# A change to a kernel

A Trainium2 kernel in raw Bass. Each change is traced through the code before it is run; then its result is given, and at the end why.

## The inputs

From the reference program:

~~~python
kernel_name = 'mk_prb_d2_jaxref_r8_6b1a92'
~~~

The reference program's inputs, by name, type and shape:

~~~text
L0_attn_hidden_states: float32 [2, 1024, 256]
L0_attn_W_qkvz: float32 [256, 12288]
L0_attn_W_ba: float32 [256, 64]
L0_attn_conv_w: float32 [8192, 4]
L0_attn_dt_bias: float32 [32]
L0_attn_A_log: float32 [32]
L0_attn_norm_w: float32 [128]
L0_attn_W_out: float32 [4096, 256]
L0_ffn_W_r: float32 [8, 256]
L0_ffn_b_r: float32 [8]
L0_ffn_W1: float32 [1024, 256]
L0_ffn_b1: float32 [1024]
L0_ffn_W2: float32 [256, 1024]
L0_ffn_b2: float32 [256]
L0_ffn_A1: float32 [8, 8, 256]
L0_ffn_B1: float32 [8, 1024, 8]
L0_ffn_A2: float32 [8, 8, 1024]
L0_ffn_B2: float32 [8, 256, 8]
L1_attn_Wq: float32 [16, 256]
L1_attn_Wk: float32 [16, 256]
L1_attn_Wog: float32 [256, 256]
L1_attn_Wig: float32 [256, 256]
L1_attn_Wo: float32 [256, 256]
L1_attn_g_norm_w: float32 [256]
L1_ffn_w_gate: float32 [256, 1024]
L1_ffn_w_up: float32 [256, 1024]
L1_ffn_w_down: float32 [1024, 256]
~~~

## The kernel

This version passes the check below. Parts that the changes do not touch are left out, as marked.

~~~python
from contextlib import ExitStack
from itertools import product
import concourse.bass as bass
from concourse import mybir
ACT = mybir.ActivationFunctionType
ALU = mybir.AluOpType
AX = mybir.AxisListType
F32 = mybir.dt.float32
F32R = mybir.dt.float32r
BF16 = mybir.dt.bfloat16
I32 = mybir.dt.int32
H = 256
TOK = 1024
NCH = 8
EXPLN = "natural_log_exp_and_others"
# ... lines 16 to 23 left out
def names(kind, *index):
    return [(kind, *i) for i in product(*(x if isinstance(x, (range, list)) else (x,) for x in index))]
# ... lines 26 to 35 left out
        self.bufs, self.last = list(bufs), [None] * len(bufs)
        self.in_turn, self.uses, self.taken = in_turn, 0, 0
    def use(self, emptied_by, urgent=False):
        self.uses += 1
        return Use(self, emptied_by, self.uses - 1, urgent)
# ... lines 41 to 44 left out
class Queues:
# ... lines 46 to 49 left out
    def add(self, engine, name, waits, cost, emit, takes=(), table=None, step=1, lat=None):
# ... lines 51 to 55 left out
        op.waits = list(waits) + self.start
# ... lines 57 to 60 left out
    def pe(self, name, waits, cost, emit, takes=()):
        self.add("tensor", name, waits, cost, emit, takes)
    def act(self, name, waits, cost, emit, table=None, takes=()):
        self.add("scalar", name, waits, cost, emit, takes, table)
    def dve(self, name, waits, cost, emit, takes=()):
        self.add("vector", name, waits, cost, emit, takes)
    def pool(self, name, waits, cost, emit, takes=()):
        self.add("gpsimd", name, waits, cost, emit, takes)
    def dma(self, name, waits, nbytes, out, src, takes=()):
        self.add("sync", name, waits, 650, lambda e: e.dma_start(out() if callable(out) else out, src() if callable(src) else src), takes, step=16, lat=2000 + nbytes / 180)
    def emptied(self, use):
        if use is None:
            return 0.0
        last = 0.0
        for name in use.emptied_by:
# ... lines 76 to 78 left out
            last = max(last, op.end + op.lat)
        return last
    def rank(self):
# ... lines 82 to 87 left out
        last = [op for op in self.list if not left[op.name]]
# ... lines 89 to 95 left out
    def order(self):
# ... lines 97 to 104 left out
        free = dict.fromkeys(engines, 0.0)
# ... lines 106 to 124 left out
        while left:
# ... lines 126 to 153 left out
            for use in op.takes:
                banks = use.banks
                i = min(range(len(banks.bufs)), key=lambda i: self.emptied(banks.last[i]))
                if banks.last[i] is not None:
                    op.waits += banks.last[i].emptied_by
# ... lines 159 to 207 left out
def act_cost(n, psum, pointers=0):
    return 0.833 * n + (50 if psum else 93) + 93 * pointers
def dve_cost(n, pointers=0, fast=False):
    return (0.52 if fast else 1.04) * n + 66 + 62 * pointers
def pool_cost(n, two=False):
    return (2.1 if two else 1.8) * n + 200
# ... lines 214 to 216 left out
    return pe.matmul(out, wl, xh, start=False, stop=stop)
class Consts:
    pass
# ... lines 220 to 228 stand in the diff
    k.nega = sb("nega", [32, 1], F32)
# ... lines 230 to 246 stand in the diff
        q.dve((pre + "_vec:st", g, c), loaded + xn_free, 340, lambda e, c=c: e.bn_stats(small[:, c, 0:6], x[:, c, :]))
        q.dve((pre + "_vec:ag", g, c), [(pre + "_vec:st", g, c)], 80, lambda e, c=c: e.bn_aggr(small[:, c, 6:8], small[:, c, 0:6]))
    cs = slice(chunks[0], chunks[-1] + 1)
    q.act((pre + "_act:ln", g), names(pre + "_vec:ag", g, chunks) + [("c_cols",)], 120,
          lambda e: e.activation(small[:, cs, 0], small[:, cs, 7], ACT.Ln, bias=k.eps5), EXPLN)
    q.act((pre + "_act:rs", g), [(pre + "_act:ln", g)], 120, lambda e: e.activation(small[:, cs, 0], small[:, cs, 0], ACT.Exp, scale=-0.5), EXPLN)
    for c in chunks:
        q.dve((pre + "_vec:xn", g, c), [(pre + "_act:rs", g)], dve_cost(256, 2, True), lambda e, c=c: e.tensor_scalar(
            xn[:, c, :], x[:, c, :], small[:, c, 6:7], small[:, c, 0:1], op0=ALU.subtract, op1=ALU.mult))
def transposed_parts(q, k, key, x, xh, xl, chunks, dst0, banks, xt_free):
    pre, g = key
    n = 128 * len(chunks)
    dst = slice(dst0, dst0 + n)
    for t in range(2):
        bank = banks.use([(pre + "_vec:xl", g, t)])
        def tr(e, t=t, bank=bank):
            for i, c in enumerate(chunks):
                ins = e.transpose(bank[:, 128 * i:128 * (i + 1)], x[:, c, 128 * t:128 * (t + 1)], k.ident[:, :])
            return ins
        q.pe((pre + "_mm:xt", g, t), names(pre + "_vec:xn", g, chunks) + [("c_id",)] + xt_free, 108 * len(chunks), tr, [bank])
        q.act((pre + "_act:xh", g, t), [(pre + "_mm:xt", g, t)], act_cost(n, True),
              lambda e, t=t, bank=bank: e.activation(xh[:, t, dst], bank[:, 0:n], ACT.Copy))
        q.dve((pre + "_vec:xl", g, t), [(pre + "_act:xh", g, t)], dve_cost(n),
              lambda e, t=t, bank=bank: e.tensor_tensor(xl[:, t, dst], bank[:, 0:n], xh[:, t, dst].bitcast(F32), op=ALU.subtract))
R2, R3, R4, R8 = range(2), range(3), range(4), range(8)
SZS, XOS, WSTGS, ES, JUNKS, WQS, KQS = 2, 2, 3, 4, 2, 6, 4
EARLY = 6
AHEAD = 20000
TILE = ((1, 0), (1, 1), (0, 0), (0, 1), (2, 0), (3, 0), (2, 1), (3, 1))
class Delta:
    def __init__(self, q, k, sb, ps, dram):
        self.q, self.k, self.dram = q, k, dram
        self.XH, self.XL = sb("XH", [128, 2, TOK], F32R), sb("XL", [128, 2, TOK], F32R)
        self.WSTG = Banks([sb(f"WSTG{i}", [128, 256], F32) for i in range(WSTGS)])
        self.WQ = [(sb(f"WQH{i}", [128, 2, 128], F32R), sb(f"WQL{i}", [128, 2, 128], F32R)) for i in range(WQS)]
        self.WBH, self.WBL = sb("WBH", [128, 2, 64], F32R), sb("WBL", [128, 2, 64], F32R)
        self.KQ = [sb(f"KQ{i}", [128, 2, 2, 512], F32) for i in R2]
        self.V = [sb("V0", [128, 4, 4, 128], F32)]
        self.NTF, self.TB = sb("NT", [128, 1056], F32), sb("TB", [128, 32, 64], F32)
        self.NT = self.NTF[:, 0:1024].rearrange("p (i j) -> p i j", j=32)
# ... lines 287 to 298 stand in the diff
        self.PJ = self.M = Banks(ps[0:4])
        self.late = ps[4:8]
        q.pool(("zero",), [], 250, lambda e: e.memset(self.HALO[:, :, :], 0.0))
    def place(self, sb, freed):
        self.freed = freed
        self.M.more(self.late, freed)
        self.ACC = sb("ACC", [128, NCH, H], F32)
        self.WZ = (sb("WZH", [128, 2, 2, 256], F32R), sb("WZL", [128, 2, 2, 256], F32R))
# ... lines 307 to 313 stand in the diff
        self.R, self.U, self.A = (sb(n, [128, 4, 128], F32) for n in "RUA")
        self.SZ = [sb(f"SZ{i}", [128, 4, 128], F32) for i in range(SZS)]
        self.XO = [sb(f"XO{i}", [128, 4, 128], F32) for i in range(XOS)]
        self.XT = sb("XT", [128, 4, 128], F32)
    def split(self, name, key, src, hi, lo, free, part=None):
# ... lines 319 to 322 left out
        q.dma(("wld:" + name, *key), [], 131072, full, src, [stg])
        q.pool((name + "_hi", *key), [("wld:" + name, *key)] + free, 1030,
               lambda e: e.tensor_scalar(hi, shaped(), 1.0, None, op0=ALU.mult))
        q.pool((name + "_lo", *key), [(name + "_hi", *key)] + free, 690,
               lambda e: e.tensor_tensor(lo, shaped(), hi.bitcast(F32), op=ALU.subtract))
    def load_qkv(self, n, tiles):
        for t in tiles:
            which, hk = TILE[t]
# ... lines 331 to 334 left out
    def load_z(self, n):
        w = self.WZ
        for hk in R2:
            for t in R2:
                cols = slice(128 * t, 128 * (t + 1))
                self.split("wz", (n, hk, t), self.dram["wq"][2 * (n % 8) + hk, 4 + t], w[0][:, hk, :, cols], w[1][:, hk, :, cols],
                           names("z", n - 1, R8) if n else self.freed)
    def load_wo(self, n):
        self.q.dma(("wo", n), names("out", n - 1, R8) if n else self.freed, 1 << 19, self.WO[:, :, :],
                   self.dram["wo"][4 * (n % 8):4 * (n % 8) + 4].rearrange("s p d -> p s d"))
    def load_gate_weights(self):
        self.split("wb", (), self.dram["wba"], self.WBH[:, :, :], self.WBL[:, :, :], [], 128)
    def tokens(self, b, g):
        q, k = self.q, self.k
        last = 8 * b - 1
        scratch = names("b64", last, R2, R2) + names("b32", last, R2) if b else []
        X = self.TB[:, :, :].rearrange("p u c -> p (u c)").rearrange("p (c d) -> p c d", c=NCH)
        chunks = range(4 * g, 4 * g + 4)
        key = ("tok", (b, g))
        q.dma((f"ld_x{g}", b), scratch, 1 << 19, X[:, 4 * g:4 * g + 4, :],
              self.dram["x"][b].rearrange("(c p) d -> p c d", p=128)[:, 4 * g:4 * g + 4, :])
        layernorm(q, k, key, X, X, self.LN, chunks, [(f"ld_x{g}", b)], [])
# ... lines 357 to 363 stand in the diff
        ex, l1 = (mine[row, 8 * i:8 * i + 8, :].rearrange("p a b -> p (a b)") for i in R2)
        rows, half = (slice(64 * g + i, 64 * g + i + 32) for i in (0, 32))
        GB = mine[:, 0:8, :].rearrange("p u c -> p (u c)")
        cols = slice(512 * g, 512 * (g + 1))
        consumed = names("tok_mm:xt", (b, g), R2)
        bank = self.PJ.use([("ga_t", b, g), ("ga_b", b, g)])
# ... lines 370 to 374 left out
        q.act(("ga_t", b, g), [("ba", b, g), ("c_cols",)] + scratch, 520, lambda e: e.activation(t, bank[0:32, :], ACT.Identity, bias=k.dtb))
        q.act(("ga_b", b, g), [("ba", b, g)] + consumed, 480, lambda e: e.activation(GB[half, :], bank[32:64, :], ACT.Exp, scale=-1.0), EXPLN)
        q.act(("ga_a", b, g), [("ga_t", b, g)] + consumed, 520, lambda e: e.activation(ex, t, ACT.Abs))
        q.act(("ga_e", b, g), [("ga_a", b, g)], 520, lambda e: e.activation(ex, ex, ACT.Exp, scale=-1.0), EXPLN)
        q.act(("ga_l", b, g), [("ga_e", b, g), ("c_cols",)], 520, lambda e: e.activation(l1, ex, ACT.Ln, bias=k.one[0:32, :]), EXPLN)
        q.dve(("gv", b, g, 0), [("ga_e", b, g)] + scratch, 350, lambda e: e.tensor_scalar(dd, ex, 1.0, 1.0, op0=ALU.add, op1=ALU.subtract))
        q.dve(("gv", b, g, 1), [("gv", b, g, 0)], 600, lambda e: e.tensor_tensor(dd, ex, dd, op=ALU.subtract))
        q.dve(("gv", b, g, 2), [("gv", b, g, 1), ("ga_l", b, g)], 600, lambda e: e.tensor_tensor(dd, l1, dd, op=ALU.add))
        q.dve(("gv", b, g, 3), [("gv", b, g, 2)], 650, lambda e: e.scalar_tensor_tensor(dd, t, 0.0, dd, op0=ALU.max, op1=ALU.add))
        q.dve(("gv", b, g, 4), [("gv", b, g, 3), ("c_nega",)], 400, lambda e: e.tensor_scalar(dd, dd, k.nega[:, :], None, op0=ALU.mult))
# ... lines 385 to 394 stand in the diff
                ins = e.transpose(bank2[:, 64 * c:64 * (c + 1)], GB[64 * g:64 * g + 64, 128 * c:128 * (c + 1)], k.ident[64 * g:64 * g + 64, 64 * g:64 * g + 64])
            return ins
# ... lines 397 to 407 stand in the diff
        bank = self.PJ.use([("tap", n, t, g)] + names("conv", n, t, g, R3) + ([] if g else [("tail", n, t)]), True)
        cols = slice(512 * g, 512 * (g + 1))
        def mm(e):
# ... lines 411 to 415 left out
        which, hk = TILE[t]
        h = 2 * (n % 8) + hk
        chan = (h, 16 + h, 32 + 2 * h, 33 + 2 * h)[which]
        cw = lambda i: k.cw[:, chan, i:i + 1]
        halo, over = self.HALO[:, t, 0:3], self.OVER[:, t]
        q.act(("tap", n, t, g), [("proj", n, t, g), ("c_cw",)], act_cost(512, True, 1), lambda e: e.activation(dst, bank[:, :], ACT.Copy, scale=cw(3)))
        if g == 0:
            q.act(("tail", n, t), [("proj", n, t, 0), ("zero",)] + ([("over", n - 1, t, 0)] if n else []), 53, lambda e: e.activation(halo, bank[:, 509:512], ACT.Copy))
# ... lines 424 to 430 left out
        for i in R3:
            after = [("conv", n, t, g, i - 1)] + ([("over_add", n, t)] if g and i == 1 else []) if i else [("tap", n, t, g)] + ([] if g else [("tail", n, t)])
            q.dve(("conv", n, t, g, i), after, 665, lambda e, i=i: e.scalar_tensor_tensor(dst[:, 3 - i:512], bank[:, 0:509 + i], cw(i), dst[:, 3 - i:512], op0=ALU.mult, op1=ALU.add))
        q.act(("silu", n, t, g), [("conv", n, t, g, 2)], act_cost(512, False), lambda e: e.activation(dst, dst, ACT.Silu), SILU)
    def kq_tile(self, n, t, g):
        q, k, par = self.q, self.k, n % 2
        which, hk = TILE[t]
        x = 1 - which
        kq = self.KQ[(2 * n + g) % KQS]
        if 2 * n + g >= KQS:
            m, mg = divmod(2 * n + g - KQS, 2)
            then = range(4 * mg, 4 * mg + 4)
# ... lines 443 to 449 stand in the diff
            for c in R4:
                ins = e.transpose(bank[:, 128 * c:128 * (c + 1)], kq[:, hk, x, 128 * c:128 * (c + 1)], k.ident[:, :])
            return ins
        dst = (self.SSQ if x else self.SSK)[par]
        old = ([("epsq", n - 2, g)] if x else [("klen", n - 2, g, 0)]) if n >= 2 else []
        q.pe(("kqt", n, t, g), [("silu", n, t, g)] + old, 432, tr, [bank])
        for c in R4:
            junk = self.JUNK.use([("sumsq", n, t, g, c)])
            q.act(("sumsq", n, t, g, c), [("kqt", n, t, g)], 251, lambda e, c=c, junk=junk: e.activation(
                junk[:, :], bank[:, 128 * c:128 * (c + 1)], ACT.Square, accum_out=dst[:, hk, 4 * g + c:4 * g + c + 1]), takes=[junk])
    def lengths(self, n, g):
# ... lines 461 to 467 stand in the diff
        q.act(("klen", n, g, 1), [("klen", n, g, 0)] + (names("vn", n - 2, R4, g) if old else []), 110,
              lambda e: e.activation(NK[:, :, cs], RK2[:, :, cs], ACT.Exp, scale=0.5), EXPLN)
        q.act(("klen", n, g, 2), [("klen", n, g, 1)], 110, lambda e: e.activation(RK2[:, :, cs], RK2[:, :, cs], ACT.Exp, scale=-1.0), EXPLN)
        bet = BET[:, cs, 4 * j:4 * j + 4].rearrange("p c (a v) -> p a v c", a=2)
        q.dve(("nb", n, g), [("klen", n, g, 2), ("bet", b, g, 1)] + (names("lp", n - 2, g, R4, R4) + names("nbw", n - 2, g, R2, R2) if old else []), 150,
              lambda e: e.tensor_tensor(NB[:, :, cs].rearrange("p (a v) c -> p a v c", a=2), bet,
                                        RK2[:, :, cs].unsqueeze(2).to_broadcast([128, 2, 2, 4]), op=ALU.mult))
        q.dve(("epsq", n, g), names("sumsq", n, range(2, 4), g, R4) + (names("var", n - 2, range(4 * g, 4 * g + 4)) if old else []), 120,
              lambda e: e.tensor_scalar(EPSQ[:, :, cs], SSQ[:, :, cs], 1e-6, 1.28e-4, op0=ALU.add, op1=ALU.mult))
# ... lines 477 to 509 stand in the diff
                slot_free = names("tr", n - 2, range(cs.start, cs.stop)) + names("pu", n - 2, range(cs.start, cs.stop)) if n >= 2 else self.freed * n
                if n == 8 and g:
                    slot_free = slot_free + [self.gated(7, c) for c in range(EARLY)]
                def kk(e, bank=bank, cp=cp, hk=hk):
                    for i in R2:
                        toks = slice(128 * (2 * cp + i), 128 * (2 * cp + i + 1))
                        ins = e.matmul(bank[:, 256 * i:256 * (i + 1)], kq[:, hk, 0, toks], kq[:, hk, :, toks], start=True, stop=True)
                    return ins
                q.pe(("kk", *u), [("silu", n, hk, g), ("silu", n, 2 + hk, g), ("nb", n, g)] + names("decay", *u, R2, R2) + slot_free, 860, kk, [bank])
                for i in R2:
                    c = 2 * cp + i
                    for v in R2:
                        s = 2 * hk + v
                        q.dve(("lp", n, g, c, s), [("kk", *u)], 400,
                              lambda e, bank=bank, i=i, c=c, s=s, v=v, E=E: e.scalar_tensor_tensor(
# ... lines 525 to 527 left out
    def values(self, n, g):
        q, k, par = self.q, self.k, n % 2
        V = self.V[(2 * n + g) % 2]
        for s in R4:
            t = 4 + s
            dst = V[:, s, :, :].rearrange("p c t -> p (c t)")
            cs = range(4 * g, 4 * g + 4)
            free = self.freed * g
            if n:
                free = names("r", n - 1, cs if g else cs[1:], R4) + ([] if g else [("r0", n - 1)]) + [("vt", n - 1, s, g)]
            self.conv_tile(n, t, g, dst, free)
            bank = self.M.use([("vn", n, s, g)], True)
            def tr(e, bank=bank, dst=dst):
                for c in R4:
                    ins = e.transpose(bank[:, 128 * c:128 * (c + 1)], dst[:, 128 * c:128 * (c + 1)], k.ident[:, :])
                return ins
            q.pe(("vt", n, s, g), [("silu", n, t, g), ("klen", n, g, 1)], 432, tr, [bank])
            nk = self.NK[par][:, s // 2, 4 * g:4 * (g + 1)].unsqueeze(2).to_broadcast([128, 4, 128])
            q.dve(("vn", n, s, g), [("vt", n, s, g)], 600, lambda e, bank=bank, dst=dst, nk=nk: e.tensor_tensor(
                dst.rearrange("p (c t) -> p c t", c=4), bank[:, :].rearrange("p (c t) -> p c t", c=4), nk, op=ALU.mult))
# ... lines 548 to 554 stand in the diff
        for z in R4:
            rows = slice(32 * z, 32 * (z + 1))
            src = LP[rows, :, :, :, 0, rows].rearrange("p g c s i -> p i g (c s)")
            q.dve(("inv_in", n, z), names("lp", n, R2, R4, R4) + nt_free, 1140, lambda e, rows=rows, src=src: e.transpose(NT[rows, :, :], src))
        q.pool(("inv_one", n), names("inv_in", n, R4), 100, lambda e: e.memset(self.NTF[:, 0:1024:33], 1.0))
        D = self.NTF[:, :].rearrange("p (k x) -> p k x", k=2)[:, :, 0:512].rearrange("p k (i j) -> p k i j", j=32)
        tmp = TB[:, :, :].rearrange("p u c -> p (u c)")
        last = ("inv_one", n)
        for i in range(2, 16):
            t = tmp[:, 0:2 * (i - 1) * i].rearrange("p (k c j) -> p k c j", k=2, j=i)
            q.dve(("inv_m", n, i), [last] + tb_free, dve_cost(2 * i * (i - 1)), lambda e, i=i, t=t: e.tensor_tensor(
                t, D[:, :, i, 0:i].unsqueeze(2).to_broadcast([128, 2, i - 1, i]), D[:, :, 0:i, 0:i - 1].rearrange("p k j c -> p k c j"), op=ALU.mult))
            q.dve(("inv_r", n, i), [("inv_m", n, i)], dve_cost(2 * i * (i - 1)), lambda e, i=i, t=t: e.tensor_reduce(
                D[:, :, i, 0:i - 1], t, axis=AX.X, op=ALU.add))
            last = ("inv_r", n, i)
# ... lines 570 to 586 left out
        for z in R4:
            rows = slice(32 * z, 32 * (z + 1))
# ... lines 589 to 595 left out
    def merge(self, n, g):
# ... lines 597 to 601 left out
        bank = self.M.use(names("a32e", n, g, R2))
        def a32(e, bank=bank):
# ... lines 604 to 611 left out
        bank = self.M.use(names("b32e", n, g, R3))
        def b32(e, bank=bank):
# ... lines 614 to 624 left out
        for h in R2:
# ... lines 626 to 632 left out
            q.act(("a64e", n, g, h), [("a64", n, g, h)], act_cost(512, True), lambda e, bank=bank, us=slice(u0 + 8 * h, u0 + 8 * h + 8): e.activation(
                TB[64:128, us, :], bank[64:128, :].rearrange("p (u c) -> p u c", c=64), ACT.Copy))
            bank = self.M.use([("b64e", n, g, h)])
# ... lines 636 to 639 left out
            q.pe(("b64", n, g, h), [("a64e", n, g, h)], 900, b64, [bank])
            q.act(("b64e", n, g, h), [("b64", n, g, h)], act_cost(512, True), lambda e, bank=bank, sl=sl: e.activation(
                lines[0:64, sl, 64:128], bank[0:64, :].rearrange("p (u c) -> p u c", c=64), ACT.Copy))
# ... lines 643 to 653 stand in the diff
        gam = lambda s: GAM[:, c, 4 * j + s:4 * j + s + 1]
        head = lambda t, s: t[:, 128 * s:128 * (s + 1)]
        state = [] if c == 0 else [("s0", n)] if c == 1 else names("s", n, c - 1, R4)
        before = (n, c - 1) if c else (n - 1, 7)
        silu = names("silu", n, R4, g)
        v = names("vn", n, R4, g)
        gates = [("gam", b, g)]
        if c < 7:
            turn = 7 * n + c
            KT = self.KT[turn % 2]
            bank = self.M.use(names("kte", n, c, R4))
            def ktr(e, bank=bank):
                for hk in R2:
                    ins = e.transpose(bank[:, 128 * hk:128 * (hk + 1)], kq[:, hk, 0, toks], k.ident[:, :])
# ... lines 668 to 687 left out
        bank = self.M.use([("u", n, c)])
# ... lines 689 to 694 left out
        if c:
# ... lines 696 to 701 left out
            q.pe(("qs", n, c), state + silu[2:4] + past, 860, qs, [bank])
            for s in R4:
                q.act(("a", n, c, s), [("qs", n, c)] + gates, 250,
                      lambda e, s=s, C3=bank: e.activation(A[:, s, :], head(C3, s), ACT.Copy, scale=gam(s)))
        if c < 7:
            bank = self.M.use(names("s", n, c, R4) if c else [("s0", n)])
            past = (n, c - 1) if c >= 2 else (n - 1, 7 - c)
            readers = [] if past[0] < 0 else [("ks", *past), ("qs", *past)] + (names("s", *past, R4) if past[1] < 7 else [])
            def ku(e, C1=bank):
                for s in R4:
                    ins = e.matmul(head(C1, s), KT[:, s, :], U[:, s, :], start=True, stop=True)
                return ins
            q.pe(("ku", n, c), [("u", n, c)] + names("kte", n, c, R4) + readers, 860, ku, [bank])
            if c == 0:
# ... lines 716 to 724 stand in the diff
                ins = e.matmul(head(C2, s), LP[:, g, cc, s, 1, :], U[:, s, :], start=True, stop=True)
            return ins
        q.pe(("pu", n, c), [("u", n, c)] + ([("qs", n, c)] if c else []) + names("lp", n, g, cc, R4), 860, pu, [bank])
        turn = 8 * n + c
        XO, SZ = self.XO[turn % XOS], self.gates_place(n, c)[0]
        free = [("ot", *divmod(turn - XOS, 8))] if turn >= XOS else []
        if c:
            q.dve(("xo", n, c), [("pu", n, c)] + names("a", n, c, R4) + free, 600, lambda e, C2=bank: e.tensor_tensor(flat(XO), C2[:, :], flat(A), op=ALU.add))
            q.pool(("xz", n, c), [("xo", n, c), ("sz", n, c)], 1250, lambda e: e.tensor_tensor(flat(XO), flat(XO), flat(SZ), op=ALU.mult))
        else:
            q.dve(("xo", n, 0), [("pu", n, 0), ("sz", n, 0)] + free, 600, lambda e, C2=bank: e.tensor_tensor(flat(XO), C2[:, :], flat(SZ), op=ALU.mult))
# ... lines 736 to 745 left out
    def gate_z(self, n, c):
        q, b = self.q, n // 8
        w = self.WZ
        SZ, free = self.gates_place(n, c)
        bank = self.PJ.use([("sz", n, c)])
        cols = slice(128 * c, 128 * (c + 1))
# ... lines 752 to 759 left out
    def output(self, n, c):
        q, k = self.q, self.k
        par, b = n % 2, n // 8
        turn = 8 * n + c
        XO, SS = self.XO[turn % XOS], self.SS[turn % XOS]
# ... lines 765 to 772 left out
        X, Y, T = SS[:, 1, :], SS[:, 2, :], SS[:, 3, :]
# ... lines 774 to 776 left out
        last = ("guess", n, c)
        for i in R3:
            steps = (lambda e: e.tensor_tensor(T, Y, Y, op=ALU.mult), lambda e: e.tensor_tensor(T, T, X, op=ALU.mult),
                     lambda e: e.tensor_scalar(T, T, -0.5, 1.5, op0=ALU.mult, op1=ALU.add), lambda e: e.tensor_tensor(Y, Y, T, op=ALU.mult))
            for m, f in enumerate(steps):
                q.pool(("newton", n, c, i, m), [last], 170, f)
                last = ("newton", n, c, i, m)
# ... lines 784 to 860 left out
def load_parts(q, group, name, src, nbytes, hi, raw, lo, after=()):
# ... lines 862 to 868 left out
def moe(q, k, nc, sb, F, Y, M, dram):
# ... lines 870 to 877 left out
    two = lambda n, *shape, dt=F32: [sb(f"{n}{i}", [128, *shape], dt) for i in R2]
# ... lines 879 to 897 left out
    for half in R2:
        rows = slice(64 * half, 64 * half + 64)
        q.act(("moe_act:hi", "b2r", half), [("moe_ld_b2r",)], 310, lambda e, rows=rows: e.activation(B2H[rows, :], b2raw, ACT.Copy))
    q.dve(("moe_vec:lo", "b2r"), names("moe_act:hi", "b2r", R2), dve_cost(256), lambda e: e.tensor_tensor(
        B2L, b2raw, B2H[64:128, :].bitcast(F32), op=ALU.subtract))
    for g in R8:
        b, quarter = divmod(g, 4)
        x, XN, XH, XL, LN, UL, P, T8, RANK, OH, OHW, W, ZS = (t[g % 2] for t in (X2, XN2, XH2, XL2, LN2, UL2, P2, T82, RANK2, OH2, OHW2, W2_, ZS2))
        before = lambda kind, *index: names(kind, g - 1, *index) if g else []
# ... lines 907 to 912 left out
        bank = M.use([("moe_act:ul", g)])
        def mm(e, bank=bank, XH=XH, XL=XL):
# ... lines 915 to 954 left out
        bank = M.use([("moe_vec:zl", g)])
        def tr(e, bank=bank):
# ... lines 957 to 965 left out
        for f in R8:
# ... lines 967 to 979 left out
            for i in R2:
# ... lines 981 to 991 left out
                free = before("moe_vec:z2", R2, i) + before("moe_vec:o", R2, i) if f == 0 else [("moe_mm:y", g, f - 1, i)]
                q.pe(("moe_mm:y", g, f, i), [("moe_vec:hl", g, f, i)] + free + parts("moe", "w2"), 820, mm2)
        for c in R2:
            cols = slice(128 * c, 128 * (c + 1))
            turn = 2 * g + c
            last = lambda kind, *index: names(kind, *divmod(turn - 1, 2), *index) if turn else []
# ... lines 998 to 1021 left out
def layer1(q, k, nc, sb, ps, dram):
# ... lines 1023 to 1031 left out
    X = [sb(f"LX{i}", [128, 4, 256], F32) for i in R3]
# ... lines 1033 to 1042 left out
    two = lambda n, *shape, dt=F32: [sb(f"{n}{i}", [128, *shape], dt) for i in R2]
# ... lines 1044 to 1048 left out
    S = [sb(f"LS{i}", [16, 256], F32) for i in range(2)]
# ... lines 1050 to 1056 left out
    CMP = sb("LCMP", [128, 6, 512], BF16)
# ... lines 1058 to 1063 left out
    def group(g):
# ... lines 1065 to 1068 left out
        before = lambda kind, *index: names(kind, g - 1, *index) if g else []
# ... lines 1070 to 1087 left out
        act = lambda what, waits, f: q.act(("l1_act:" + what, g), waits, 150, f, EXPLN)
# ... lines 1089 to 1099 left out
        bank = M.use(names("l1_act:ex", g, R4))
        gf = GF[:, :, :].rearrange("p c d -> p (c d)")
        def cums(e, bank=bank, gf=gf):
# ... lines 1103 to 1119 left out
        for c in R4:
# ... lines 1121 to 1137 left out
            for h in R2:
                n = 2 * (4 * g + c) + h
                old, new = S[n % 2], S[(n + 1) % 2]
                rows = slice(64 * h, 64 * h + 64)
# ... lines 1142 to 1193 left out
        for s in R2:
            ha = HA.use(low(g, s))
            part = 2 * g + s
            last = lambda kind, *index: names(kind, *divmod(part - 1, 2), *index) if part else []
# ... lines 1198 to 1213 left out
            cp = lambda n: CMP[:, n, :]
# ... lines 1215 to 1228 left out
        for c in R4:
            cols = slice(128 * c, 128 * (c + 1))
# ... lines 1231 to 1236 left out
            res = RES.use([(f"store_out{turn % 4}", g, c)])
            q.pe(("l1_mm:d", g, c), low(g, 0) + low(g, 1) + parts("l1", "wdown") + [("l1_vec:z", g, c)], 2600, mm, [ob, res])
            q.dve(("l1_vec:res", g, c), [("l1_mm:d", g, c), ("l1_vec:z", g, c)], 340, lambda e, ob=ob, c=c, x=x, res=res: e.tensor_tensor(res[:, :], x[:, c, :], ob[:, 0:256], op=ALU.add))
# ... lines 1240 to 1257 stand in the diff
        d.run(mid, mid)
    q.start = [("store_acc", 1)]
    with ExitStack() as mem:
        layer1(q, k, nc, lambda name, shape, dt: mem.enter_context(nc.sbuf_tensor(name, shape, dt)), ps, dram)
    q.emit()
    return q
def layout(inp):
    import numpy as np
    c = np.ascontiguousarray
    f32 = np.float32
    two = lambda w: c(w.reshape(2, 128, -1).transpose(1, 0, 2))
    w = inp["L0_attn_W_qkvz"].reshape(2, 128, 16, 6, 128).transpose(2, 3, 1, 0, 4)
    ba = inp["L0_attn_W_ba"].reshape(2, 128, 16, 4)
    wba = np.concatenate([ba[..., 2:].reshape(2, 128, 32), ba[..., :2].reshape(2, 128, 32)], 2).transpose(1, 0, 2)
# ... lines 1272 to 1282 stand in the diff
    w2 = np.concatenate([inp["L0_ffn_W2"].T, inp["L0_ffn_A2"].reshape(64, 1024).T], 1).reshape(8, 128, 320).transpose(1, 0, 2)
    rows = np.zeros((128, 344), f32)
    rows[:, 0:8] = inp["L0_ffn_b1"].reshape(8, 128).T
    rows[:, 8:16] = inp["L0_ffn_b_r"][None]
    rows[:, 16:272] = inp["L0_ffn_b2"][None]
    e = np.arange(8)
    rows[:, 272:336] = (e[None, :] < e[:, None]).reshape(1, 64)
    wqk = np.concatenate([inp["L1_attn_Wq"], inp["L1_attn_Wk"], inp["L1_attn_Wig"]], 0).T
    order = (4 * np.arange(256).reshape(2, 1, 128) + np.arange(4).reshape(1, 4, 1)).reshape(-1)
    l1c = np.zeros((128, 770), f32)
    t, i = np.arange(128)[:, None], np.arange(128)[None, :]
    same = t // 64 == i // 64
    tri = (same & (t <= i)).astype(f32)
    l1c[:, 0:128] = tri
    l1c[:, 128:256] = (same & (t % 64 < 32)) - tri
    l1c[:, 256:384] = tri - same
    l1c[:, 384:386] = np.arange(128)[:, None] // 64 == np.arange(2)[None, :]
    l1c[:, 386:642] = inp["L1_attn_g_norm_w"][None]
# ... lines 1301 to 1311 stand in the diff
    import concourse.bacc as _bacc
    from concourse import mybir as _mybir
    from concourse.bass_utils import run_bass_kernel_spmd as _run
# ... lines 1315 to 1317 left out
    for name in _INS:
        a = _np.ascontiguousarray(laid[name])
        arrays[f"in_{name}_dram"] = a
        args.append(nc.dram_tensor(f"in_{name}_dram", a.shape, _mybir.dt.from_np(a.dtype), kind="ExternalInput").ap())
    for i, (shape, dtype) in enumerate(_OUTS):
        args.append(nc.dram_tensor(f"out_{i}_dram", shape, _mybir.dt.from_np(_np.dtype(dtype)), kind="ExternalOutput").ap())
    two_layer_block(nc, *args)
    r = _run(nc, [arrays], core_ids=[0])
    return r.results[0]["out_0_dram"]
~~~

## The check

Each version is built for the chip and then run in the instruction-level simulator with its race detector on. The run must end, and the outputs must be finite and agree with the reference within bounds. A version can fail by a data race, a semaphore race, a deadlock, NaN or inf, wrong values, a read of memory that it has not written, or a refusal by the build. The simulator fills memory that was never written with NaN and refuses most reads of bytes that still belong to an earlier tile.

## Change 1, to the kernel above

~~~diff
--- before.py
+++ after.py
@@ -220,9 +220,6 @@
 def constants(sb):
     k = Consts()
     k.ident = sb("ident", [128, 128], F32)
-    k.identb = sb("identb", [128, 128], BF16)
-    k.maskb = sb("maskb", [128, 512], BF16)
-    k.sel = sb("sel", [128, 32], F32R)
     k.cols = sb("cols", [128, 16], F32)
     k.cw = sb("cw", [128, 64, 4], F32)
     k.scanmask = sb("scanmask", [128, 128], F32)
@@ -230,17 +227,13 @@
     k.eps5, k.eps6, k.one = k.cols[:, 0:1], k.cols[:, 1:2], k.cols[:, 2:3]
     k.alog, k.dtb, k.normw = k.cols[0:32, 3:4], k.cols[0:32, 4:5], k.cols[:, 5:6]
     return k
-def load_constants(q, k, tmp, dram):
+def load_constants(q, k, dram):
     q.dma(("c_id",), [], 65536, k.ident[:, :], dram["ident"])
     q.dma(("c_cols",), [], 8192, k.cols[:, :], dram["cols"])
-    q.dma(("c_tmp",), [], 278528, tmp, dram["masks"][:, 0:544])
-    q.dma(("c_scan",), [], 65536, k.scanmask[:, :], dram["masks"][:, 544:672])
+    q.dma(("c_scan",), [], 65536, k.scanmask[:, :], dram["scanmask"])
     q.dma(("c_cw",), [], 131072, k.cw[:, :, :], dram["cw"])
-    q.act(("c_act", 0), [("c_id",)], 200, lambda e: e.activation(k.identb[:, :], k.ident[:, :], ACT.Copy))
-    q.act(("c_act", 1), [("c_tmp",)], 500, lambda e: e.activation(k.maskb[:, :], tmp[:, 0:512], ACT.Copy))
-    q.act(("c_act", 2), [("c_tmp",)], 120, lambda e: e.activation(k.sel[:, :], tmp[:, 512:544], ACT.Copy))
-    q.act(("c_act", 3), [("c_cols",)], 100, lambda e: e.activation(k.nega[:, :], k.alog, ACT.Exp), EXPLN)
-    q.dve(("c_nega",), [("c_act", 3)], 100, lambda e: e.tensor_scalar(k.nega[:, :], k.nega[:, :], -1.0, None, op0=ALU.mult))
+    q.act(("c_exp",), [("c_cols",)], 100, lambda e: e.activation(k.nega[:, :], k.alog, ACT.Exp), EXPLN)
+    q.dve(("c_nega",), [("c_exp",)], 100, lambda e: e.tensor_scalar(k.nega[:, :], k.nega[:, :], -1.0, None, op0=ALU.mult))
 def layernorm(q, k, key, x, xn, small, chunks, loaded, xn_free):
     pre, g = key
     for c in chunks:
@@ -287,12 +280,11 @@
         self.HALO, self.OVER = sb("HALO", [128, 8, 5], F32), sb("OVER", [128, 8, 3, 3], F32)
         self.E = Banks([sb(f"E{i}", [128, 2, 2, 128], F32) for i in range(ES)])
         self.JUNK = Banks([sb(f"JUNK{i}", [128, 128], BF16) for i in range(JUNKS)])
-        self.G2 = sb("G2", [128, 512], F32R)
-        self.GATES = [tuple(sb(f"{n}0", [128, NCH, 32], F32) for n in ("NGC", "GAM", "BET"))]
+        self.GATES = [tuple(sb(f"{n}0", [128, NCH, 32], F32) for n in ("GAM", "BET", "EBC", "NGC"))]
         two = lambda n: [sb(f"{n}{i}", [128, 2, NCH], F32) for i in range(2)]
         self.SSK, self.SSQ, self.NK, self.RK2, self.EPSQ = (two(n) for n in ("SSK", "SSQ", "NK", "RK2", "EPSQ"))
         four = lambda n: [sb(f"{n}{i}", [128, 4, NCH], F32) for i in range(2)]
-        self.NB, self.NBW, self.EBC = (four(n) for n in ("NB", "NBW", "EBC"))
+        self.NB, self.NBW = (four(n) for n in ("NB", "NBW"))
         self.SS = [sb(f"SS{i}", [128, 4, 4], F32) for i in range(XOS)]
         self.LN = sb("LN", [128, NCH, 8], F32)
         self.LP = [sb(f"LP{i}", [128, 2, 4, 4, 2, 128], F32) for i in range(1)]
@@ -307,7 +299,7 @@
         self.WO = sb("WO", [128, 4, 256], F32)
         self.LP.append(sb("LP1", [128, 2, 4, 4, 2, 128], F32))
         self.KQ += [sb(f"KQ{i}", [128, 2, 2, 512], F32) for i in range(2, KQS)]
-        self.GATES.append(tuple(sb(f"{n}1", [128, NCH, 32], F32) for n in ("NGC", "GAM", "BET")))
+        self.GATES.append(tuple(sb(f"{n}1", [128, NCH, 32], F32) for n in ("GAM", "BET", "EBC", "NGC")))
         self.V.append(sb("V1", [128, 4, 4, 128], F32))
         self.KT = [sb(f"KT{i}", [128, 4, 128], F32) for i in range(2)]
         self.S = [sb(f"S{i}", [128, 4, 128], F32) for i in range(2)]
@@ -357,7 +349,7 @@
         old = names("proj", range(8 * b - 8, 8 * b), R8, g) + names("z", range(8 * b - 8, 8 * b), chunks) + [("ba", b - 1, g)] if b else []
         transposed_parts(q, k, key, X, self.XH, self.XL, chunks, 512 * g, self.PJ, old)
         xh = names("tok_act:xh", (b, g), R2) + names("tok_vec:xl", (b, g), R2)
-        NGC, GAM, BET = self.GATES[b]
+        GAM, BET, EBC, NGC = self.GATES[b]
         row = slice(64 * (1 - g), 64 * (1 - g) + 32)
         mine = self.TB[:, 16 * g:16 * g + 16, :]
         t, dd = (self.NT[row, 16 * i:16 * i + 16, :].rearrange("p a b -> p (a b)") for i in R2)
@@ -385,10 +377,7 @@
         for c in R4:
             q.dve(("scan", b, g, c), [("gv", b, g, 4), ("c_scan",)] + consumed, 330, lambda e, c=c: e.tensor_tensor_scan(
                 GB[rows, 128 * c:128 * (c + 1)], k.scanmask[row, :], dd[:, 128 * c:128 * (c + 1)], 0.0, op0=ALU.mult, op1=ALU.add))
-        old = names("gcb", range(8 * b - 8, 8 * b), g, R2, R2) if b else []
-        q.dve(("g_hi", b, g), names("scan", b, g, R4) + old, 350, lambda e: e.tensor_copy(self.G2[rows, :], GB[rows, :]))
-        q.dve(("g_lo", b, g), [("g_hi", b, g)] + old, 600, lambda e: e.tensor_tensor(
-            self.G2[half, :], GB[rows, :], self.G2[rows, :].bitcast(F32), op=ALU.subtract))
+        q.dma(("store_g", b, g), names("scan", b, g, R4), 65536, self.dram["decays"][b, :, cols], GB[rows, :])
         bank2 = self.PJ.use([("ngc", b, g), ("gam", b, g), ("bet", b, g, 0)])
         def tr64(e):
             for c in R4:
@@ -397,11 +386,15 @@
         q.pe(("gtr", b, g), names("scan", b, g, R4) + [("ga_b", b, g)], 240, tr64, [bank2])
         v = lambda: bank2[:, 0:256].rearrange("p (c h) -> p c h", c=4)
         cs = slice(4 * g, 4 * g + 4)
+        q.act(("gam", b, g), [("gtr", b, g)], act_cost(128, True), lambda e: e.activation(GAM[:, cs, :], v()[:, :, 0:32], ACT.Exp), EXPLN)
         q.act(("ngc", b, g), [("gtr", b, g)], act_cost(128, True), lambda e: e.activation(NGC[:, cs, :], v()[:, :, 0:32], ACT.Copy, scale=-1.0))
-        q.act(("gam", b, g), [("gtr", b, g)], act_cost(128, True), lambda e: e.activation(GAM[:, cs, :], v()[:, :, 0:32], ACT.Exp), EXPLN)
         q.dve(("bet", b, g, 0), [("gtr", b, g), ("ngc", b, g), ("gam", b, g)], 200, lambda e: e.tensor_scalar(
             BET[:, cs, :], v()[:, :, 32:64], 1.0, -1.0, op0=ALU.add, op1=ALU.mult))
         q.dve(("bet", b, g, 1), [("bet", b, g, 0)], 1150, lambda e: e.reciprocal(BET[:, cs, :], BET[:, cs, :]))
+        bank3 = self.PJ.use([("ebc", b, g)])
+        q.pe(("last", b, g), [("gam", b, g), ("c_id",)], 220, lambda e: e.matmul(
+            bank3[:, 0:128], k.ident[:, 127:128].to_broadcast([128, 128]), GAM[:, cs, :], start=True, stop=True), [bank3])
+        q.act(("ebc", b, g), [("last", b, g)], act_cost(128, True), lambda e: e.activation(EBC[:, cs, :].rearrange("p c h -> p (c h)"), bank3[:, 0:128], ACT.Copy))
     def conv_tile(self, n, t, g, dst, dst_free):
         q, k, b = self.q, self.k, n // 8
         w = self.WQ[(8 * n + t) % WQS]
@@ -443,7 +436,7 @@
             free = names("kk", m, mg, R2, R2) + names("kqt", m, R4, mg) + names("ktr", m, then[:3] if mg else then)
             free += names("ks", m, then if mg else then[1:]) + names("qs", m, then if mg else then[1:])
         else:
-            free = self.freed if n else names("c_act", range(1, 3))
+            free = self.freed if n else []
         self.conv_tile(n, t, g, kq[:, hk, x, :], free)
         bank = self.M.use(names("sumsq", n, t, g, R4), True)
         def tr(e):
@@ -461,7 +454,7 @@
         q, k, par, b, j = self.q, self.k, n % 2, n // 8, n % 8
         cs = slice(4 * g, 4 * (g + 1))
         SSK, SSQ, NK, RK2, EPSQ, NB = (x[par] for x in (self.SSK, self.SSQ, self.NK, self.RK2, self.EPSQ, self.NB))
-        BET = self.GATES[b][2]
+        BET = self.GATES[b][1]
         old = n >= 2
         q.act(("klen", n, g, 0), names("sumsq", n, R2, g, R4) + [("c_cols",)] + ([("nb", n - 2, g)] if old else []), 110,
               lambda e: e.activation(RK2[:, :, cs], SSK[:, :, cs], ACT.Ln, bias=k.eps6), EXPLN)
@@ -477,33 +470,25 @@
     def products(self, n, g):
         q, k, par, b, j = self.q, self.k, n % 2, n // 8, n % 8
         kq = self.KQ[(2 * n + g) % KQS]
-        NGC = self.GATES[b][0]
-        NB, NBW, EBC = self.NB[par], self.NBW[par], self.EBC[par]
+        NB, NBW = self.NB[par], self.NBW[par]
+        NGC = self.GATES[b][3]
         for cp in R2:
-            rows, cols = slice(64 * g, 64 * g + 64), slice(256 * cp, 256 * (cp + 1))
             for hk in R2:
                 u = (n, g, cp, hk)
                 cs = slice(4 * g + 2 * cp, 4 * g + 2 * cp + 2)
                 pair = range(2 * cp, 2 * cp + 2)
                 heads = range(2 * hk, 2 * hk + 2)
-                E = self.E.use(names("lp", n, g, pair, heads) + [("nbw", *u)])
-                bank = self.M.use(names("decay", *u, R2, R2) + [("ebc", *u)], True)
-                ebc_free = names("s", n - 2, range(max(1, cs.start), min(7, cs.stop)), R4) if n >= 2 else []
-                def gcb(e, bank=bank, rows=rows, cols=cols, hk=hk):
-                    for v in R2:
-                        head = 4 * j + 2 * hk + v
-                        e.matmul(bank[:, 256 * v:256 * (v + 1)], k.sel[rows, head:head + 1].to_broadcast([64, 128]), self.G2[rows, cols], start=v == 0, stop=False)
-                    return e.matmul(bank[:, :], k.identb[:, :], k.maskb[:, :], start=False, stop=True)
-                q.pe(("gcb", *u), [("g_hi", b, g), ("g_lo", b, g), ("ngc", b, g), ("c_act", 0), ("c_act", 1), ("c_act", 2)] + ebc_free, 430, gcb, [bank, E])
+                E = self.E.use(names("lp", n, g, pair, heads) + [("nbw", *u)], True)
+                head = 4 * j + 2 * hk
+                rows = self.dram["decays"][b, head:head + 2, 256 * (2 * g + cp):256 * (2 * g + cp + 1)]
+                rows = bass.AP(rows.tensor, rows.offset, [[0, 128], *rows.ap])
+                q.dma(("gld", *u), [("store_g", b, g)], 262144, lambda E=E: E[:, :, :, :].rearrange("p v c t -> p v (c t)"), rows, [E])
+                q.pool(("gmask", *u), [("gld", *u)], 640, lambda e, E=E: e.affine_select(
+                    E[:, :, :, :], E[:, :, :, :], [[0, 2], [0, 2], [1, 128]], ALU.is_ge, -1e30, base=0, channel_multiplier=-1))
                 for v in R2:
                     for c in R2:
-                        q.act(("decay", *u, v, c), [("gcb", *u)], 250,
-                              lambda e, bank=bank, v=v, c=c, E=E, cp=cp, head=4 * j + 2 * hk + v: e.activation(
-                                  E[:, v, c, :], bank[:, 256 * v + 128 * c:256 * v + 128 * (c + 1)], ACT.Exp,
-                                  bias=NGC[:, 4 * g + 2 * cp + c, head:head + 1]), EXPLN)
-                q.act(("ebc", *u), [("gcb", *u)], 60,
-                      lambda e, bank=bank, hk=hk, cs=cs: e.activation(
-                          EBC[:, 2 * hk:2 * hk + 2, cs], bank[:, :].rearrange("p (v c t) -> p v c t", v=2, c=2)[:, :, :, 127], ACT.Exp), EXPLN)
+                        q.act(("decay", *u, v, c), [("gmask", *u), ("ngc", b, g)], 295, lambda e, v=v, c=c, E=E, cs=cs, head=head: e.activation(
+                            E[:, v, c, :], E[:, v, c, :], ACT.Exp, bias=NGC[:, cs.start + c, head + v:head + v + 1]), EXPLN)
                 q.dve(("nbw", *u), names("decay", *u, R2, R2) + [("nb", n, g)] + (names("kte", n - 2, range(cs.start, min(7, cs.stop)), R4) if n >= 2 else []), 100,
                       lambda e, hk=hk, cs=cs, E=E: e.tensor_tensor(NBW[:, 2 * hk:2 * hk + 2, cs], NB[:, 2 * hk:2 * hk + 2, cs], E[:, :, :, 127], op=ALU.mult))
                 bank = self.M.use(names("lp", n, g, pair, heads))
@@ -548,7 +533,7 @@
     def inverse(self, n):
         q = self.q
         NT, TB, LP = self.NT, self.TB, self.LP[n % 2]
-        scratch = names("gtr", n // 8, R2) + names("g_lo", n // 8, R2)
+        scratch = names("gtr", n // 8, R2) + names("store_g", n // 8, R2)
         first = n in (0, 8)
         nt_free = scratch if first else names("b32", n - 1, R2) + names("inv_out", n - 1, R4) + names("inv_tb", n - 1, R2)
         tb_free = scratch if first else names("b64", n - 1, R2, R2)
@@ -643,11 +628,11 @@
     def chunk(self, n, c):
         q, k, b, j = self.q, self.k, n // 8, n % 8
         par, (g, cc) = n % 2, divmod(c, 4)
-        GAM = self.GATES[b][1]
+        GAM, EBC = self.GATES[b][0], self.GATES[b][2]
         LP = self.LP[n % 2]
         kq, V = self.KQ[(2 * n + g) % KQS], self.V[(2 * n + g) % 2]
         toks = slice(128 * cc, 128 * (cc + 1))
-        NBW, EBC = self.NBW[par], self.EBC[par]
+        NBW = self.NBW[par]
         old, new = self.S[c % 2], self.S[(c + 1) % 2]
         R, U, A = self.R, self.U, self.A
         flat = lambda t: t[:, :, :].rearrange("p s t -> p (s t)")
@@ -716,9 +701,8 @@
                 q.act(("s0", n), [("ku", n, 0)], act_cost(512, True), lambda e, C1=bank: e.activation(flat(new), C1[:, :], ACT.Copy))
             else:
                 for s in R4:
-                    u = (n, g, cc // 2, s // 2)
-                    q.dve(("s", n, c, s), [("ku", n, c), ("ebc", *u)] + state, 265, lambda e, s=s, C1=bank: e.scalar_tensor_tensor(
-                        new[:, s, :], old[:, s, :], EBC[:, s, c:c + 1], head(C1, s), op0=ALU.mult, op1=ALU.add))
+                    q.dve(("s", n, c, s), [("ku", n, c), ("ebc", b, g)] + state, 265, lambda e, s=s, C1=bank: e.scalar_tensor_tensor(
+                        new[:, s, :], old[:, s, :], EBC[:, c, 4 * j + s:4 * j + s + 1], head(C1, s), op0=ALU.mult, op1=ALU.add))
         bank = self.M.use([("xo", n, c)])
         def pu(e, C2=bank):
             for s in R4:
@@ -1240,18 +1224,19 @@
             q.dma((f"store_out{turn % 4}", g, c), [("l1_vec:res", g, c)], 131072, tokens(dram["out"], g)[:, c, :], lambda res=res: res[:, :])
     for g in R4:
         group(g)
-def two_layer_block(nc, x, wq, wba, cw, wo, cols, ident, masks, w1, a1, b1r, w2, b2r, rows, wqk, wog, woo, wgate, wup, wdown, l1c, out):
+def two_layer_block(nc, x, wq, wba, cw, wo, cols, ident, scanmask, w1, a1, b1r, w2, b2r, rows, wqk, wog, woo, wgate, wup, wdown, l1c, out):
     ctx = ExitStack()
     mid = nc.dram_tensor("mid", (2, TOK, H), F32, kind="Internal").ap()
+    decays = nc.dram_tensor("decays", (2, 32, TOK), F32, kind="Internal").ap()
     ps = [ctx.enter_context(nc.psum_tensor(f"ps{i}", [128, 512], F32)) for i in range(8)]
-    dram = dict(x=x, wq=wq, wba=wba, cw=cw, wo=wo, cols=cols, ident=ident, masks=masks, w1=w1, a1=a1, b1r=b1r, w2=w2, b2r=b2r,
-                rows=rows, wqk=wqk, wog=wog, woo=woo, wgate=wgate, wup=wup, wdown=wdown, l1c=l1c, out=out, mid=mid)
+    dram = dict(x=x, wq=wq, wba=wba, cw=cw, wo=wo, cols=cols, ident=ident, scanmask=scanmask, w1=w1, a1=a1, b1r=b1r, w2=w2, b2r=b2r,
+                rows=rows, wqk=wqk, wog=wog, woo=woo, wgate=wgate, wup=wup, wdown=wdown, l1c=l1c, out=out, mid=mid, decays=decays)
     q = Queues(nc, ctx)
     k = constants(lambda name, shape, dt: ctx.enter_context(nc.sbuf_tensor(name, shape, dt)))
     with ExitStack() as whole:
         sb = lambda name, shape, dt: whole.enter_context(nc.sbuf_tensor(name, shape, dt))
         d = Delta(q, k, sb, ps, dram)
-        load_constants(q, k, d.KQ[1][:, :, :, :].rearrange("p h x t -> p (h x t)")[:, 0:544], dram)
+        load_constants(q, k, dram)
         with ExitStack() as mem:
             stored = moe(q, k, nc, lambda name, shape, dt: mem.enter_context(nc.sbuf_tensor(name, shape, dt)), d.PJ, (ps[4:6], ps[6:8]), d.M, dram)
         d.place(sb, stored)
@@ -1272,11 +1257,7 @@
     cols = np.zeros((128, 16), f32)
     cols[:, 0], cols[:, 1], cols[:, 2] = 1e-5, 1e-6, 1.0
     cols[:32, 3], cols[:32, 4], cols[:, 5] = inp["L0_attn_A_log"], inp["L0_attn_dt_bias"], inp["L0_attn_norm_w"]
-    masks = np.zeros((128, 672), f32)
-    j, i = np.arange(128)[:, None], np.arange(512)[None, :] % 128
-    masks[:, :512] = np.where(i < j, -1e30, 0.0)
-    masks[:, 512:544] = np.arange(128)[:, None] % 32 == np.arange(32)[None, :]
-    masks[:, 544:] = np.arange(128)[None, :] > 0
+    scanmask = np.broadcast_to(np.arange(128)[None, :] > 0, (128, 128)).astype(f32)
     a1 = np.concatenate([inp["L0_ffn_A1"].reshape(64, 256), inp["L0_ffn_W_r"]], 0).T
     b1r = inp["L0_ffn_B1"].transpose(0, 2, 1).reshape(64, 1024)
     b2r = inp["L0_ffn_B2"].transpose(0, 2, 1).reshape(64, 256)
@@ -1301,11 +1282,11 @@
     l1c[:, 642:770] = -tri
     return dict(x=inp["L0_attn_hidden_states"], wq=c(w).reshape(16, 6, 128, 256), wba=c(wba).reshape(128, 128),
                 cw=c(inp["L0_attn_conv_w"].reshape(64, 128, 4).transpose(1, 0, 2)), wo=inp["L0_attn_W_out"].reshape(32, 128, 256),
-                cols=cols, ident=np.eye(128, dtype=f32), masks=masks, w1=two(inp["L0_ffn_W1"].T), a1=two(a1),
+                cols=cols, ident=np.eye(128, dtype=f32), scanmask=scanmask, w1=two(inp["L0_ffn_W1"].T), a1=two(a1),
                 b1r=np.concatenate([b1r, b1r], 0), w2=c(w2), b2r=b2r, rows=rows, wqk=two(wqk),
                 wog=two(inp["L1_attn_Wog"].T), woo=two(inp["L1_attn_Wo"].T), wgate=two(inp["L1_ffn_w_gate"][:, order]),
                 wup=two(inp["L1_ffn_w_up"][:, order]), wdown=c(inp["L1_ffn_w_down"][order].reshape(8, 128, 256).transpose(1, 0, 2)), l1c=l1c)
-_INS = ["x", "wq", "wba", "cw", "wo", "cols", "ident", "masks", "w1", "a1", "b1r", "w2", "b2r", "rows", "wqk", "wog", "woo", "wgate", "wup", "wdown", "l1c"]
+_INS = ["x", "wq", "wba", "cw", "wo", "cols", "ident", "scanmask", "w1", "a1", "b1r", "w2", "b2r", "rows", "wqk", "wog", "woo", "wgate", "wup", "wdown", "l1c"]
 _OUTS = [((2, 1024, 256), "float32")]
 def kernel(**inputs):
     import numpy as _np
~~~

### Trace

1. Hunks in the diff's order.
 - `constants`, `load_constants`: drop `identb`, `maskb`, `sel`, the `tmp` load into `KQ[1]` and `c_act` 0 to 2. `c_act` 3 becomes `c_exp`, and `scanmask` comes from its own input.
 - `Delta`: `G2` and the per-parity `EBC` go. `GATES` becomes GAM, BET, EBC, NGC, each [128, 8, 32].
 - `place`: the same tuple for batch 1.
 - `tokens`: new unpack order. `g_hi`/`g_lo` give way to DMA `store_g` into DRAM `decays`. `gam` and `ngc` swap. Matmul `last` and copy `ebc` are added on `bank3`.
 - `kq_tile`: the first wait list becomes empty.
 - `lengths`, `products`, `inverse`, `chunk`: gate indices change in all but `inverse`. `gcb` becomes DMA `gld`, then Pool `gmask`, then `decay` in place in E. `scratch` names `store_g`, and `s` reads the new EBC.
 - `two_layer_block`, `layout`, `_INS`: `masks` becomes `scanmask`, and `decays` (2, 32, 1024) is declared.

2. Space. Per partition, identb 256, maskb 1024, sel 128 and G2 2048 bytes go, and the old EBC pair (2 × 128 = 256) goes too. Each new EBC is 8·32·4 = 1024 bytes. During `moe` only the first exists, so the change is 1024 − 3712. After `place` it is 2048 − 3712. Both are below zero, so space cannot run out from this.

3. Constants. `c_nega` waits `("c_exp",)`, which writes `k.nega` after `c_cols`. The old mask load used `KQ[1]`; with it gone, `free = self.freed if n else []` leaves nothing to protect for n = 0. KQ0 and KQ1 are created in `__init__`, so no `freed` is needed there. `scanmask` is float32 [128, 128], 0 at column 0 and 1 elsewhere, the old columns 544 to 671. `_INS` and the parameter list both hold it eighth, so arguments line up. Whether an omitted line of `moe` or `layer1` names `k.identb` is not printed.

4. Is the stored row block the right one? `GB` is [128, 512] and `rows` is 64g to 64g+31. For g = 0 the DMA moves partitions 0 to 31 to `decays[0, :, 0:512]`; for g = 1 partitions 64 to 95 to columns 512 to 1023. Both sides are 32 × 512. It waits `names("scan", b, g, R4)`, all four writers of those columns. Neither side is PSUM.

5. Who overwrites GB while the store reads it? `ex` and `l1` use rows 64(1−g) of the same half of TB, so other partitions. `ga_b` writes `half`, 32 partitions further on. The first later writer of TB is `inv_m`, whose `tb_free` for n = 0 and 8 is `scratch`, now with `names("store_g", n // 8, R2)`. `ld_x` of batch 1 waits `b64` of n = 7, which follows that chain back to `inverse(0)`. Closed by the changed `scratch` line.

6. DRAM write then read. For n = 0, g = 0, cp = 0, hk = 0 the source is `decays[0, 0:2, 0:256]`, access [[1024, 2], [1, 256]], with [0, 128] put in front: 128 × 2 × 256. The target E [128, 2, 2, 128] viewed `p v (c t)` has the same shape. Middle trip n = 5, g = 1, cp = 0, hk = 1: head 22, columns 512 to 767. Last, n = 15, g = 1, cp = 1, hk = 1: head = 28 + 2 = 30, rows 30:32, columns 256·3 = 768 to 1023, in bounds. The Trainium skill's page "DMA: Bandwidth & Descriptors" says that a DMA reading what another wrote must wait for its completion semaphore; `[("store_g", b, g)]` on `gld` names that store. A repeated source is allowed there; only a repeated destination is the hazard.

7. Can the semaphores of these DMAs mix? That page also warns that two DMAs in flight on one semaphore can meet each other's waits. `store_g` for g = 0 and g = 1 may overlap, and up to four `gld` may be in flight. The passing names `ld_x{g}` and `store_out{turn % 4}` make this a real question, since `store_g` carries g only as an index. On the other side, `wld:` loads run over three WSTG slots with the slot absent from the name. How `Queues.add` and `emit` map names and slots to semaphores is in the lines left out, so this stays open and no failure follows from printed lines.

8. E's reuse. `self.E.use(names("lp", ...) + [("nbw", *u)], True)` is taken by `gld`, its first writer. Readers after `decay` are four `lp` and `nbw`, both listed. With ES = 4, the fifth `gld` waits for one slot's `lp` and `nbw`, through `op.waits += banks.last[i].emptied_by`. `gmask` waits `gld`; each `decay` waits `gmask` and `ngc`; `kk` waits all four. Every edge runs forward, and `kk` no longer needs `gcb`. The urgent flag's effect lies in omitted lines; no printed edge makes a cycle.

9. Mask and values. `affine_select` evaluates −p + t and keeps where it is ≥ 0, filling −1e30 where t < p. The old mask was −1e30 for `i < j`, the same triangle. GpSimd works on SBUF only here. Exp of −1e30 + NGC is 0, and where kept it is exp(g_t − g_p). The masking precedes Exp, so no large positive difference is exponentiated. `head + v` and `cs.start + c` equal the old bias indices 4j+2hk+v and 4g+2cp+c.

10. The matmul `last`. The stationary operand is column 127 of the identity repeated 128 times, so out[m, n] = GAM[127, n] for the 4 × 32 columns, 128 fp32 in one bank with `start=True`. GAM is finite, so zeros times it give no NaN. Both operands are F32 in SBUF, and `c_id` and `gam` are waited on. `ebc` copies the bank into EBC[:, cs, :] and is the bank's emptying operation. exp of the chunk's last cumulative value is what the old `ebc` took from `[:, :, :, 127]`. A collision on bank3 closes with `PJ.use([("ebc", b, g)])` and the wait on `last`; on bank2, `bet` still waits `ngc` and `gam`.

11. Readers of the gates. `lengths` takes index 1 = BET, `products` index 3 = NGC, `chunk` indices 0 and 2 = GAM and EBC. `s` for c = 1 reads EBC[:, 1, 4j+s] after `("ebc", b, 0)`; c = 4 and c = 6 wait for g = 1. Batch 1 has its own set, so no write meets batch 0's late readers. EBC1 lies in reused memory, but `ebc` follows `gam`, which follows `ld_x` of batch 1, `b64` of n = 7 and the `lp` that waited `freed` at n = 1. The old `ebc_free` guarded the parity reuse, which no longer exists.

12. Weighing. Data flow, shapes, masks and memory reuse close on printed lines. The riskiest new access is `gld` reading `decays`, closed by `[("store_g", b, g)]`. What remains is a semaphore race if the unseen emitter shares one semaphore among overlapping `store_g` or `gld`; it is possible, not shown. The forecast is a pass, with that race as the main alternative.

Verdict before the run: it passes the check (chance of passing: 66 in 100).

### Result

The version failed with a semaphore race.

~~~text
SemaphoreRace: SP (I-44026) waits for semaphore $214 store_g >= 48, which can be met by SP (I-44019) (incremented it to 48) and also by SP (I-44021) (incremented it to 64): on hardware the wait may pass after either.
~~~

## Trying a fix

Step 7: semaphore $214 `store_g`, SP's wait I-44026 for 48 and the two overlapping stores, I-44019 reaching 48 and I-44021 reaching 64, which share it. Each half `g` needs its own name, as `ld_x{g}` has, in the store and in both waits.

~~~diff
--- before.py
+++ after.py
@@ -378,5 +378,5 @@
             q.dve(("scan", b, g, c), [("gv", b, g, 4), ("c_scan",)] + consumed, 330, lambda e, c=c: e.tensor_tensor_scan(
                 GB[rows, 128 * c:128 * (c + 1)], k.scanmask[row, :], dd[:, 128 * c:128 * (c + 1)], 0.0, op0=ALU.mult, op1=ALU.add))
-        q.dma(("store_g", b, g), names("scan", b, g, R4), 65536, self.dram["decays"][b, :, cols], GB[rows, :])
+        q.dma((f"store_g{g}", b, g), names("scan", b, g, R4), 65536, self.dram["decays"][b, :, cols], GB[rows, :])
         bank2 = self.PJ.use([("ngc", b, g), ("gam", b, g), ("bet", b, g, 0)])
         def tr64(e):
@@ -483,5 +483,5 @@
                 rows = self.dram["decays"][b, head:head + 2, 256 * (2 * g + cp):256 * (2 * g + cp + 1)]
                 rows = bass.AP(rows.tensor, rows.offset, [[0, 128], *rows.ap])
-                q.dma(("gld", *u), [("store_g", b, g)], 262144, lambda E=E: E[:, :, :, :].rearrange("p v c t -> p v (c t)"), rows, [E])
+                q.dma(("gld", *u), [(f"store_g{g}", b, g)], 262144, lambda E=E: E[:, :, :, :].rearrange("p v c t -> p v (c t)"), rows, [E])
                 q.pool(("gmask", *u), [("gld", *u)], 640, lambda e, E=E: e.affine_select(
                     E[:, :, :, :], E[:, :, :, :], [[0, 2], [0, 2], [1, 128]], ALU.is_ge, -1e30, base=0, channel_multiplier=-1))
@@ -534,5 +534,5 @@
         q = self.q
         NT, TB, LP = self.NT, self.TB, self.LP[n % 2]
-        scratch = names("gtr", n // 8, R2) + names("store_g", n // 8, R2)
+        scratch = names("gtr", n // 8, R2) + [(f"store_g{g}", n // 8, g) for g in R2]
         first = n in (0, 8)
         nt_free = scratch if first else names("b32", n - 1, R2) + names("inv_out", n - 1, R4) + names("inv_tb", n - 1, R2)
~~~

Each name now has two stores, one per batch. Batch 1's follows `ld_x`, which waits `b64` of n = 7, behind `inverse(0)` and its wait for batch 0's stores, so neither count is ambiguous. One more semaphore is likely needed, and fits if room remains. `gld` could race likewise, but the stop came at batch 1's stores, after many batch 0 loads; its slots likely have separate semaphores. A pass is likelier than not. Chance of passing: 82 in 100.

The patched version passed the check.

The pass confirms separate names for the two halves in the simulator; the patched version was not run on a chip. The patch cures the fault: each wait counts stores of one half only. The two halves may still overlap and no part of the change is undone; the price is one more DMA name. That the `gld` slots have separate semaphores remains a guess at left-out lines; the pass shows only that no race was reported there.

## Why change 1 failed

The deciding rule comes from the Trainium skill's page "DMA: Bandwidth & Descriptors": when two DMAs in flight share a semaphore, a wait for the earlier one's count can pass before its data has landed, because up to 16 engines finish independently and a later store's increments can fill that count. `gld` could then read rows of `decays` that have not landed, so a chip could be harmed too (not run). Before the change, `g_hi` and `g_lo` on the Vector engine wrote `G2`, with no DMA to count.

The trace in hindsight. Step 7 reached the right place, then left it: "this stays open and no failure follows from printed lines". It set the slot-free `wld:` name against the naming evidence without drawing the contrast that `wld:` passes `[stg]` and `gld` passes `[E]` in `takes`. `store_g` takes nothing. The printed DMAs without `takes` that could overlap put the distinguishing index in the string, `f"ld_x{g}"` and `f"store_out{turn % 4}"`. That pattern points to a semaphore chosen by the first element, with `g` in the tuple making no difference. The message agrees: its semaphore is labelled `store_g`, and 64 is four stores at 16 each, two halves in each of two batches.

Step 6 had already closed the read with `[("store_g", b, g)]`, as if the tuple were a private semaphore. Step 12 repeated that closure and ranked the race second. Step 5's conclusion about TB stands, since `scratch` waits for both stores of the batch, a count that needs every increment. The open question about several `gld` in flight is not what the message reports. The patched version keeps the `gld` name and its `[E]`, and the simulator accepted it; the chip is not settled by that.

To carry over. When a DMA is added to this queue builder, compare its name string and `takes` with those of existing overlapping DMAs. If two unordered DMAs share one semaphore and the later can be issued before a wait for the earlier one's count has passed, that wait is unsafe, though a wait for the full count of both is sound.
